# A change to a kernel

A Trainium2 kernel in Tile for eight cores. Each change is traced through the code before it is run; then its result is given, and at the end why.

## The inputs

From the reference program:

~~~python
kernel_name = 'mk_xattn_ffn_d1_seqx_r8_8fce42'
~~~

The reference program's inputs, by name, type and shape, before any split over the cores:

~~~text
x: bfloat16 [16, 128, 128]
ctx_1024: bfloat16 [16, 120, 128]
L0_xattn_Wq_c: bfloat16 [128, 128]
L0_xattn_bq_c: bfloat16 [128]
L0_xattn_Wk_s: bfloat16 [128, 128]
L0_xattn_bk_s: bfloat16 [128]
L0_xattn_Wv_s: bfloat16 [128, 128]
L0_xattn_bv_s: bfloat16 [128]
L0_xattn_Wq_s: bfloat16 [128, 128]
L0_xattn_bq_s: bfloat16 [128]
L0_xattn_Wk_c: bfloat16 [128, 128]
L0_xattn_bk_c: bfloat16 [128]
L0_xattn_Wv_c: bfloat16 [128, 128]
L0_xattn_bv_c: bfloat16 [128]
L0_xattn_Wg: bfloat16 [128, 256]
L0_xattn_bg: bfloat16 [128]
L0_ffn_gate_w: bfloat16 [128, 16]
L0_ffn_gate_b: bfloat16 [16]
L0_ffn_shared_wg: bfloat16 [128, 64]
L0_ffn_shared_wu: bfloat16 [128, 64]
L0_ffn_shared_wd: bfloat16 [64, 128]
L0_ffn_experts_wg: bfloat16 [16, 128, 64]
L0_ffn_experts_wu: bfloat16 [16, 128, 64]
L0_ffn_experts_wd: bfloat16 [16, 64, 128]
~~~

## The kernel

This version passes the check below. Parts that the changes do not touch are left out, as marked.

~~~python
import numpy as np
import ml_dtypes
from concourse import mybir, bass
from concourse.libnrt import PhysicalAddress, logical_to_physical_core_id, get_dma_mask_from_physical
ACT = mybir.ActivationFunctionType
ALU = mybir.AluOpType
AX = mybir.AxisListType
BF = mybir.dt.bfloat16
F32 = mybir.dt.float32
P = 128
L = 128
KC = 120
SC = float(1.0 / np.sqrt(128.0))
# ... lines 14 to 16 left out
def _interp_T():
    pos = (np.arange(L, dtype=np.float32) + 0.5) * np.float32(KC / L) - np.float32(0.5)
    pos = np.clip(pos, 0.0, KC - 1)
    lo = np.floor(pos).astype(np.int64)
    hi = np.minimum(lo + 1, KC - 1)
# ... lines 22 to 27 left out
def kernel(tc, ins, outs):
    nc = tc.nc
    V, S, T, G = nc.vector, nc.scalar, nc.tensor, nc.gpsimd
# ... lines 31 to 35 left out
    with tc.sbuf_pool(name="sb", bufs=1) as sb, tc.psum_pool(name="ps", bufs=1) as pp, \
            tc.manual_schedule(engines={ET.PE, ET.Activation, ET.DVE, ET.Pool, ET.SP}):
        PB = [pp.tile([P, 512], F32, tag=f"ps{i}", name=f"bank{i}") for i in range(8)]
        def st(shape, dt, name):
            return sb.tile(shape, dt, name=name)
        W, B = {}, {}
# ... lines 42 to 44 left out
        It = st([P, P], BF, "I")
        I = It[:]
        V.memset(It[:], 1.0)
        G.affine_select(out=It[:], in_=It[:], compare_op=ALU.is_equal, fill=0.0, base=0, pattern=[[-1, P]], channel_multiplier=1)
# ... lines 49 to 51 left out
        load(nc.sync, "X", ins["x"][:, :, :].rearrange("b l d -> l b d"), [P, 2, P], ld)
        load(nc.scalar, "C", ins["ctx_1024"][:, :, :].rearrange("b l d -> l b d"), [KC, 2, P], ld)
        X, C = [ld["X"][:, b, :] for b in range(2)], ld["C"]
        S.preload_act_table_set("exp_and_others")
        load(nc.gpsimd, "Wq_s", g("Wq_s")[:, :], [P, P], W)
        load(nc.gpsimd, "Wq_c", g("Wq_c")[:, :], [P, P], W)
        load(nc.gpsimd, "Wg", g("Wg")[:, :], [P, 256], W)
        load(nc.gpsimd, "Wv_c", g("Wv_c")[:, :], [P, P], W)
        load(nc.sync, "Wk_c", g("Wk_c")[:, :], [P, P], W)
        load(nc.sync, "bq_s", g("bq_s")[:].unsqueeze(1), [P, 1], B)
        load(nc.sync, "Wk_s", g("Wk_s")[:, :], [P, P], W)
        load(nc.sync, "bq_c", g("bq_c")[:].unsqueeze(1), [P, 1], B)
        load(nc.sync, "Wv_s", g("Wv_s")[:, :], [P, P], W)
        load(nc.sync, "MT", mt_d[0:KC, :], [KC, P], ld)
        load(nc.sync, "bv_c", g("bv_c")[:].unsqueeze(1), [P, 1], B)
        load(nc.sync, "bv_s", g("bv_s")[:].unsqueeze(1), [P, 1], B)
        load(nc.sync, "bg", g("bg")[:].unsqueeze(1), [P, 1], B)
        load(nc.sync, "WEG", f("experts_wg")[:, :, :].rearrange("e d i -> d e i"), [P, 16, 64], ld)
        load(nc.sync, "WEU", f("experts_wu")[:, :, :].rearrange("e d i -> d e i"), [P, 16, 64], ld)
        load(nc.sync, "GW", f("gate_w")[:, :], [P, 16], ld)
        load(nc.sync, "GB", f("gate_b")[:].unsqueeze(0), [1, 16], ld)
        load(nc.sync, "WSG", f("shared_wg")[:, :], [P, 64], ld)
        load(nc.sync, "WSU", f("shared_wu")[:, :], [P, 64], ld)
        load(nc.sync, "WED", f("experts_wd")[:, :, :].rearrange("e (i j) d -> (e i) j d", j=8), [P, 8, P], ld)
        ld["WSD"] = st([P, P], BF, "WSD")
        for b in range(2):
            nc.sync.dma_start(out=ld["WSD"][64 * b:64 * b + 64, :], in_=f("shared_wd")[:, :])
        MT, GW, GB, WSG, WSU, WSD, WED = (ld[k] for k in ("MT", "GW", "GB", "WSG", "WSU", "WSD", "WED"))
        wgf = ld["WEG"][:].rearrange("d e i -> d (e i)").rearrange("d (p j) -> d j p", j=8)
        wuf = ld["WEU"][:].rearrange("d e i -> d (e i)").rearrange("d (p j) -> d j p", j=8)
        mhalf = st([P, 1], F32, "mhalf")
        G.memset(mhalf[:], -0.5)
        stt = {}
        for n in range(2):
            for b in range(2):
                s = stt[n, b] = st([P, 9], F32, f"st{n}{b}")
                V.memset(s[:, 6:8], 0.0)
                V.memset(s[:, 8:9], 128.0 * 1e-5)
        ones = st([1, P], BF, "ones")
        V.memset(ones[:], 1.0)
        R = st([P, 5, P], BF, "R")
        V.tensor_scalar(R[:, 0, :], I, -1.0, None, op0=ALU.mult)
        V.tensor_copy(R[:, 2, :], I)
        V.tensor_copy(R[:, 3, :], I)
        IP = st([P, P], BF, "IP")
        V.tensor_copy(IP[:].rearrange("p (t h) -> p t h", t=2), I.rearrange("p (h t) -> p t h", t=2))
        mvs, rss = {}, {}
        def bn(n, b, src):
            V.bn_stats(stt[n, b][:, 0:6], src)
        def aggr(n, b):
            mvs[n, b] = st([P, 2], F32, f"mv{n}{b}")
            V.bn_aggr(mvs[n, b][:], stt[n, b][:])
        for n in range(2):
            for b in range(2):
                rss[n, b] = st([P, 1], F32, f"rs{n}{b}")
        def power(n, b):
            G.tensor_tensor(rss[n, b][:], mvs[n, b][:, 1:2], mhalf[:], op=ALU.pow)
        def ln_apply(n, b, dst, src):
            V.tensor_scalar(dst, src, mvs[n, b][:, 0:1], rss[n, b][:], op0=ALU.subtract, op1=ALU.mult)
        XN = [st([P, P], BF, f"XN{b}") for b in range(2)]
        XT = [st([P, P], BF, f"XT{b}") for b in range(2)]
        CT = st([P, 2, KC], BF, "CT")
        A = [st([P, P], BF, f"A{k}") for k in range(2)]
        U = st([P, 2], BF, "U")
        G1 = st([P, 2, KC], BF, "G1")
        G2 = st([P, 2, KC], BF, "G2")
        RV1 = st([P, 2, P], BF, "RV1")
        RV2 = st([P, 2, P], BF, "RV2")
        NM1, NM2 = ([st([n, 1], F32, f"nm{k}{b}") for b in range(2)] for k, n in ((1, P), (2, KC)))
        Z1, Z2 = ([st([n, 1], F32, f"z{k}{b}") for b in range(2)] for k, n in ((1, P), (2, KC)))
        E1, E2 = ([st([n, P + KC - n], BF, f"E{k}{b}") for b in range(2)] for k, n in ((1, P), (2, KC)))
        M1, M2 = ([st([n, P], BF, f"M{k}{b}") for b in range(2)] for k, n in ((1, P), (2, KC)))
        T1, T2 = ([st([n, P], BF, f"T{k}{b}") for b in range(2)] for k, n in ((1, KC), (2, P)))
        VV1, VV2 = ([st([n, 2, P], BF, f"VV{k}{b}") for b in range(2)] for k, n in ((1, KC), (2, P)))
        TH, GD, X1 = ([st([P, P], F32, f"{n}{b}") for b in range(2)] for n in ("TH", "GD", "X1"))
        XC, DG, XB, XHT, WB = ([st([P, P], BF, f"{n}{b}") for b in range(2)] for n in ("XC", "DG", "XB", "XHT", "WB"))
        th, wt = ([st([P, 16], F32, f"{n}{b}") for b in range(2)] for n in ("th", "wt"))
        m8 = [st([P, 8], F32, f"m8{b}") for b in range(2)]
        den = [st([P, 1], F32, f"den{b}") for b in range(2)]
        wn = [st([P, 16, 8], BF, f"wn{b}") for b in range(2)]
        bh = [(b, h) for b in range(2) for h in range(2)]
        sl, hub, hm, H = ({k: st([P, 4, P], BF, f"{n}{k[0]}{k[1]}") for k in bh} for n in ("sl", "hub", "hm", "H"))
        HS, ss = st([P, P], BF, "HS"), st([P, P], BF, "ss")
        O = [st([P, P], BF, f"O{b}") for b in range(2)]
        every = [st([64, 8, 2 * P], BF, f"every{b}") for b in range(2)]
# ... lines 137 to 163 stand in the diff
        S.copy(XT[0][:], xt0)
# ... lines 165 to 406 stand in the diff
            for arm in tc.SwitchCoreId([mybir.EngineType.Pool, mybir.EngineType.SP], n=128):
                rank = arm.logical % 8
                phys = [logical_to_physical_core_id(arm.logical - rank + r, arm.node_id_4, trn_type="TRN2") for r in range(8)]
                masks = [get_dma_mask_from_physical(p, phys[0]) for p in phys]
                pa = PhysicalAddress.from_phys(phys[0])
                for b in range(2):
                    for t in range(2):
                        cc.remote_dma(every[b][:, rank, P * t:P * t + P], O[b][64 * t:64 * t + 64, :], remote_sem=cc.sems[b], pid=pa.pnc, routing_id=pa.rid, dma_engine_mask=masks[rank])
                if rank == 0:
                    for b in range(2):
                        cc.wait_inc(cc.sems[b], 2 * sum(bin(m).count("1") for m in masks), acquire=[every[b][:]])
                        for q in range(0, 64, 32):
                            nc.sync.dma_start(out=out[:, :, :].rearrange("(r b) (h t) d -> b h r (t d)", b=2, t=2)[b, q:q + 32], in_=every[b][q:q + 32])
~~~

## The check

Each version is built for the chip and then run in the instruction-level simulator with its race detector on. The run must end, and the outputs must be finite and agree with the reference within bounds. A version can fail by a data race, a semaphore race, a deadlock, NaN or inf, wrong values, a read of memory that it has not written, or a refusal by the build. The simulator fills memory that was never written with NaN and refuses most reads of bytes that still belong to an earlier tile. Tile gives a tile its slot at its first write; tiles of one tag take their slots in the order in which the code first writes them, while other ready work may be reordered; a deadlock over slots is found when the kernel is built.

## Change 1, to the kernel above

~~~diff
--- before.py
+++ after.py
@@ -137,27 +137,27 @@
         def fill(z, n, cols=128):
             for _ in range(n):
                 T.matmul(z[:, 0:cols], I, FZ[:, 0:cols], start=True, stop=True)
-        bn(0, 0, X[0][:])
         fz = PB[0][:]
         fill(fz, 5, 512)
         cu = PB[1][0:P, 0:2 * KC].rearrange("p (a q) -> p a q", a=2)
         T.matmul(cu[:, 0, :], C[:, 0, :], I[0:KC, 0:KC], start=True, stop=True)
         T.matmul(cu[:, 1, :], C[:, 1, :], I[0:KC, 0:KC], start=True, stop=True)
         S.copy(CT[:], cu)
-        u = PB[2][0:P, 0:2]
-        T.matmul(u[:, 1:2], W["Wk_c"][:], B["bq_s"][:], start=True, stop=True)
-        a2 = PB[3][0:P, 0:P]
+        fill(fz, 2)
+        a2 = PB[2][0:P, 0:P]
         T.matmul(a2, W["Wq_s"][:], W["Wk_c"][:], start=True, stop=True)
+        bn(0, 0, X[0][:])
         S.mul(A[1][:], a2, SC)
-        S.mul(U[:, 1:2], u[:, 1:2], SC)
-        a1 = PB[4][0:P, 0:P]
+        a1 = PB[3][0:P, 0:P]
         T.matmul(a1, W["Wk_s"][:], W["Wq_c"][:], start=True, stop=True)
         aggr(0, 0)
         power(0, 0)
+        u = PB[4][0:P, 0:2]
+        T.matmul(u[:, 1:2], W["Wk_c"][:], B["bq_s"][:], start=True, stop=True)
         bn(0, 1, X[1][:])
-        S.mul(A[0][:], a1, SC)
         aggr(0, 1)
         ln_apply(0, 0, XN[0][:], X[0][:])
+        S.mul(A[0][:], a1, SC)
         xt0 = PB[5][0:P, 0:P]
         T.matmul(xt0, XN[0][:], I, start=True, stop=True)
         power(0, 1)
@@ -165,242 +165,246 @@
         g20 = PB[6][0:P, 0:KC]
         T.matmul(g20, A[1][:], CT[:, 0, :], start=True, stop=True)
         T.matmul(u[:, 0:1], W["Wk_s"][:], B["bq_c"][:], start=True, stop=True)
-        ln_apply(0, 1, XN[1][:], X[1][:])
+        S.mul(U[:, 0:1], u[:, 0:1], SC)
         wgt = PB[7][0:P, 0:2 * P].rearrange("p (a q) -> p a q", a=2)
         T.matmul(wgt[:, 0, :], W["Wg"][:, 0:P], I, start=True, stop=True)
         T.matmul(wgt[:, 1, :], W["Wg"][:, P:256], I, start=True, stop=True)
         g10 = PB[1][0:P, 0:KC]
         T.matmul(g10, A[0][:], CT[:, 0, :], start=True, stop=True)
-        V.tensor_copy(G1[:, 0, :], g10)
-        S.copy(G2[:, 0, :], g20)
-        S.mul(U[:, 0:1], u[:, 0:1], SC)
-        g11 = PB[3][0:P, 0:KC]
+        ln_apply(0, 1, XN[1][:], X[1][:])
+        g21 = PB[2][0:P, 0:KC]
+        T.matmul(g21, A[1][:], CT[:, 1, :], start=True, stop=True)
+        V.tensor_copy(G2[:, 0, :], g20)
+        xt1 = PB[3][0:P, 0:P]
+        T.matmul(xt1, XN[1][:], I, start=True, stop=True)
+        V.tensor_copy(R[:, 1:5:3, :], wgt)
+        S.mul(U[:, 1:2], u[:, 1:2], SC)
+        s20 = PB[5][0:KC, 0:P]
+        T.matmul(s20, U[:, 1:2].to_broadcast([P, KC]), XT[0][:], start=True, stop=False)
+        T.matmul(s20, G2[:, 0, :], XT[0][:], start=False, stop=True)
+        S.copy(G1[:, 0, :], g10)
+        g11 = PB[4][0:P, 0:KC]
         T.matmul(g11, A[0][:], CT[:, 1, :], start=True, stop=True)
-        S.copy(R[:, 1:5:3, :], wgt)
-        g21 = PB[4][0:P, 0:KC]
-        T.matmul(g21, A[1][:], CT[:, 1, :], start=True, stop=True)
-        V.tensor_copy(G2[:, 1, :], g21)
-        s20 = PB[5][0:KC, 0:P]
-        T.matmul(s20, G2[:, 0, :], XT[0][:], start=True, stop=False)
+        s10 = PB[6][0:P, 0:KC]
+        T.matmul(s10, U[:, 0:1].to_broadcast([P, P]), CT[:, 0, :], start=True, stop=False)
+        T.matmul(s10, XT[0][:], G1[:, 0, :], start=False, stop=True)
+        S.copy(XT[1][:], xt1)
         S.copy(G1[:, 1, :], g11)
-        T.matmul(s20, U[:, 1:2].to_broadcast([P, KC]), XT[0][:], start=False, stop=True)
-        xt1 = PB[6][0:P, 0:P]
-        T.matmul(xt1, XN[1][:], I, start=True, stop=True)
-        s10 = PB[2][0:P, 0:KC]
-        T.matmul(s10, XT[0][:], G1[:, 0, :], start=True, stop=False)
-        T.matmul(s10, U[:, 0:1].to_broadcast([P, P]), CT[:, 0, :], start=False, stop=True)
-        V.tensor_reduce(NM2[0][:], s20, axis=AX.X, op=ALU.max, negate=True)
+        rv2 = PB[1][0:P, 0:2 * P].rearrange("p (a q) -> p a q", a=2)
+        T.matmul(rv2, W["Wv_c"][:], R[:, 3:5, :], start=True, stop=True)
         with tc.collective(replica_groups=[list(range(8))], shared_outs=[every[0][:], every[1][:]], sems=2) as cc:
+            s11 = PB[7][0:P, 0:KC]
+            T.matmul(s11, U[:, 0:1].to_broadcast([P, P]), CT[:, 1, :], start=True, stop=False)
+            V.tensor_copy(G2[:, 1, :], g21)
+            V.tensor_reduce(NM2[0][:], s20, axis=AX.X, op=ALU.max, negate=True)
+            S.activation(E2[0][:], s20, ACT.Exp, bias=NM2[0][:], accum_out=Z2[0][:])
+            rv1 = PB[3][0:P, 0:2 * P].rearrange("p (a q) -> p a q", a=2)
+            T.matmul(rv1, W["Wv_s"][:], R[:, 0:2, :], start=True, stop=True)
             V.tensor_reduce(NM1[0][:], s10, axis=AX.X, op=ALU.max, negate=True)
-            S.copy(XT[1][:], xt1)
-            rv2 = PB[1][0:P, 0:2 * P].rearrange("p (a q) -> p a q", a=2)
-            T.matmul(rv2, W["Wv_c"][:], R[:, 3:5, :], start=True, stop=True)
+            s21 = PB[2][0:KC, 0:P]
+            T.matmul(s21, U[:, 1:2].to_broadcast([P, KC]), XT[1][:], start=True, stop=False)
+            T.matmul(s21, G2[:, 1, :], XT[1][:], start=False, stop=True)
+            S.activation(E1[0][:], s10, ACT.Exp, bias=NM1[0][:], accum_out=Z1[0][:])
+            T.matmul(s11, XT[1][:], G1[:, 1, :], start=False, stop=True)
             V.tensor_copy(RV2[:], rv2)
-            rv1 = PB[7][0:P, 0:2 * P].rearrange("p (a q) -> p a q", a=2)
-            T.matmul(rv1, W["Wv_s"][:], R[:, 0:2, :], start=True, stop=True)
-            S.activation(E2[0][:], s20, ACT.Exp, bias=NM2[0][:], accum_out=Z2[0][:])
-            S.activation(E1[0][:], s10, ACT.Exp, bias=NM1[0][:], accum_out=Z1[0][:])
-            fill(fz, 2)
-            s11 = PB[3][0:P, 0:KC]
-            T.matmul(s11, XT[1][:], G1[:, 1, :], start=True, stop=False)
-            s21 = PB[4][0:KC, 0:P]
-            T.matmul(s21, G2[:, 1, :], XT[1][:], start=True, stop=False)
             V.reciprocal(Z2[0][:], Z2[0][:])
-            T.matmul(s21, U[:, 1:2].to_broadcast([P, KC]), XT[1][:], start=False, stop=True)
             V.tensor_reduce(NM2[1][:], s21, axis=AX.X, op=ALU.max, negate=True)
-            T.matmul(s11, U[:, 0:1].to_broadcast([P, P]), CT[:, 1, :], start=False, stop=True)
-            S.copy(RV1[:], rv1)
-            v20 = PB[6][0:P, 0:2 * P].rearrange("p (a q) -> p a q", a=2)
+            v20 = PB[4][0:P, 0:2 * P].rearrange("p (a q) -> p a q", a=2)
             T.matmul(v20, XT[0][:], RV2[:], start=True, stop=True)
             F0 = PB[5][0:P, 0:3 * P].rearrange("p (a q) -> p a q", a=3)
             T.matmul(F0, B["bv_c"][:].to_broadcast([P, P]), R[:, 2:5, :], start=True, stop=True)
             T.matmul(F0[:, 0:3:2, :], B["bv_s"][:].to_broadcast([P, P]), R[:, 0:2, :], start=False, stop=False, skip_group_check=True)
             T.matmul(F0[:, 2, :], B["bg"][:].to_broadcast([P, P]), I, start=False, stop=False, skip_group_check=True)
             T.matmul(F0[:, 1, :], I, X[0][:], start=False, stop=False, skip_group_check=True)
+            S.copy(RV1[:], rv1)
             V.reciprocal(Z1[0][:], Z1[0][:])
+            V.tensor_reduce(NM1[1][:], s11, axis=AX.X, op=ALU.max, negate=True)
             G.tensor_tensor(M2[0][:], MT[:], Z2[0][:].to_broadcast([KC, P]), op=ALU.mult)
-            V.tensor_reduce(NM1[1][:], s11, axis=AX.X, op=ALU.max, negate=True)
+            t20 = PB[1][0:P, 0:P]
+            T.matmul(t20, E2[0][:], M2[0][:], start=True, stop=True)
+            S.activation(E2[1][:], s21, ACT.Exp, bias=NM2[1][:], accum_out=Z2[1][:])
+            v10 = PB[6][0:KC, 0:2 * P].rearrange("p (a q) -> p a q", a=2)
+            T.matmul(v10, CT[:, 0, :], RV1[:], start=True, stop=True)
             V.tensor_copy(VV2[0][:], v20)
+            v21 = PB[3][0:P, 0:2 * P].rearrange("p (a q) -> p a q", a=2)
+            T.matmul(v21, XT[1][:], RV2[:], start=True, stop=True)
             G.tensor_tensor(M1[0][:], I, Z1[0][:].to_broadcast([P, P]), op=ALU.mult)
-            S.activation(E2[1][:], s21, ACT.Exp, bias=NM2[1][:], accum_out=Z2[1][:])
+            t10 = PB[2][0:KC, 0:P]
+            T.matmul(t10, E1[0][:], M1[0][:], start=True, stop=True)
             V.reciprocal(Z2[1][:], Z2[1][:])
-            v10 = PB[1][0:KC, 0:2 * P].rearrange("p (a q) -> p a q", a=2)
-            T.matmul(v10, CT[:, 0, :], RV1[:], start=True, stop=True)
+            V.tensor_copy(T2[0][:], t20)
+            S.activation(E1[1][:], s11, ACT.Exp, bias=NM1[1][:], accum_out=Z1[1][:])
             S.copy(VV1[0][:], v10)
-            t20 = PB[2][0:P, 0:P]
-            T.matmul(t20, E2[0][:], M2[0][:], start=True, stop=True)
-            v21 = PB[7][0:P, 0:2 * P].rearrange("p (a q) -> p a q", a=2)
-            T.matmul(v21, XT[1][:], RV2[:], start=True, stop=True)
-            t10 = PB[4][0:KC, 0:P]
-            T.matmul(t10, E1[0][:], M1[0][:], start=True, stop=True)
             G.tensor_tensor(M2[1][:], MT[:], Z2[1][:].to_broadcast([KC, P]), op=ALU.mult)
-            v11 = PB[6][0:KC, 0:2 * P].rearrange("p (a q) -> p a q", a=2)
+            V.tensor_copy(T1[0][:], t10)
+            V.reciprocal(Z1[1][:], Z1[1][:])
+            v11 = PB[4][0:KC, 0:2 * P].rearrange("p (a q) -> p a q", a=2)
             T.matmul(v11, CT[:, 1, :], RV1[:], start=True, stop=True)
-            S.activation(E1[1][:], s11, ACT.Exp, bias=NM1[1][:], accum_out=Z1[1][:])
-            V.tensor_copy(T2[0][:], t20)
-            V.tensor_copy(T1[0][:], t10)
-            S.copy(VV2[1][:], v21)
             T.matmul(F0[:, 2, :], T2[0][:], VV2[0][:, 1, :], start=False, stop=False, skip_group_check=True)
             T.matmul(F0[:, 0:2, :], T2[0][:], VV2[0][:, 0, :].unsqueeze(1).to_broadcast([P, 2, P]), start=False, stop=False, skip_group_check=True)
             T.matmul(F0[:, 0:3:2, :], T1[0][:], VV1[0][:], start=False, stop=False, skip_group_check=True)
-            t21 = PB[2][0:P, 0:P]
+            t21 = PB[7][0:P, 0:P]
             T.matmul(t21, E2[1][:], M2[1][:], start=True, stop=True)
-            V.reciprocal(Z1[1][:], Z1[1][:])
-            F1 = PB[1][0:P, 0:3 * P].rearrange("p (a q) -> p a q", a=3)
+            V.tensor_scalar(M1[1][:], I, Z1[1][:], None, op0=ALU.mult)
+            fill(fz, 2)
+            S.copy(VV2[1][:], v21)
+            S.activation(TH[0][:], F0[:, 2, :], ACT.Tanh, scale=0.5)
+            t11 = PB[1][0:KC, 0:P]
+            T.matmul(t11, E1[1][:], M1[1][:], start=True, stop=True)
+            F1 = PB[2][0:P, 0:3 * P].rearrange("p (a q) -> p a q", a=3)
             T.matmul(F1, B["bv_c"][:].to_broadcast([P, P]), R[:, 2:5, :], start=True, stop=True)
             T.matmul(F1[:, 0:3:2, :], B["bv_s"][:].to_broadcast([P, P]), R[:, 0:2, :], start=False, stop=False, skip_group_check=True)
             T.matmul(F1[:, 2, :], B["bg"][:].to_broadcast([P, P]), I, start=False, stop=False, skip_group_check=True)
             T.matmul(F1[:, 1, :], I, X[1][:], start=False, stop=False, skip_group_check=True)
-            V.tensor_scalar(M1[1][:], I, Z1[1][:], None, op0=ALU.mult)
-            S.activation(TH[0][:], F0[:, 2, :], ACT.Tanh, scale=0.5)
+            S.copy(VV1[1][:], v11)
             V.tensor_copy(T2[1][:], t21)
+            S.copy(T1[1][:], t11)
+            T.matmul(F1[:, 2, :], T2[1][:], VV2[1][:, 1, :], start=False, stop=False, skip_group_check=True)
+            T.matmul(F1[:, 0:2, :], T2[1][:], VV2[1][:, 0, :].unsqueeze(1).to_broadcast([P, 2, P]), start=False, stop=False, skip_group_check=True)
+            T.matmul(F1[:, 0:3:2, :], T1[1][:], VV1[1][:], start=False, stop=False, skip_group_check=True)
+            fill(fz, 2)
             V.scalar_tensor_tensor(GD[0][:], TH[0][:], 1.0, F0[:, 0, :], op0=ALU.add, op1=ALU.mult)
-            t11 = PB[4][0:KC, 0:P]
-            T.matmul(t11, E1[1][:], M1[1][:], start=True, stop=True)
             V.scalar_tensor_tensor(X1[0][:], GD[0][:], -0.5, F0[:, 1, :], op0=ALU.mult, op1=ALU.add)
             bn(1, 0, X1[0][:])
-            S.copy(VV1[1][:], v11)
-            fill(fz, 2)
             aggr(1, 0)
-            T.matmul(F1[:, 2, :], T2[1][:], VV2[1][:, 1, :], start=False, stop=False, skip_group_check=True)
-            T.matmul(F1[:, 0:2, :], T2[1][:], VV2[1][:, 0, :].unsqueeze(1).to_broadcast([P, 2, P]), start=False, stop=False, skip_group_check=True)
-            S.copy(T1[1][:], t11)
-            T.matmul(F1[:, 0:3:2, :], T1[1][:], VV1[1][:], start=False, stop=False, skip_group_check=True)
+            power(1, 0)
             S.activation(TH[1][:], F1[:, 2, :], ACT.Tanh, scale=0.5)
-            fy = PB[3][:]
+            V.scalar_tensor_tensor(GD[1][:], TH[1][:], 1.0, F1[:, 0, :], op0=ALU.add, op1=ALU.mult)
+            fy = PB[0][:]
             fill(fy, 4, 512)
-            power(1, 0)
-            V.scalar_tensor_tensor(GD[1][:], TH[1][:], 1.0, F1[:, 0, :], op0=ALU.add, op1=ALU.mult)
-            fill(fz, 2)
             V.tensor_scalar(XC[0][:], X1[0][:], mvs[1, 0][:, 0:1], None, op0=ALU.subtract)
             V.scalar_tensor_tensor(X1[1][:], GD[1][:], -0.5, F1[:, 1, :], op0=ALU.mult, op1=ALU.add)
             lg = PB[0][0:P, 0:2 * 16].rearrange("p (a q) -> p a q", a=2)
             T.matmul(lg, ones[:], GB[:].unsqueeze(1).to_broadcast([1, 2, 16]), start=True, stop=True)
             V.tensor_scalar(DG[0][:], IP[:], rss[1, 0][:], None, op0=ALU.mult)
             bn(1, 1, X1[1][:])
-            G.tensor_copy(XB[0][:], X1[0][:])
-            aggr(1, 1)
-            V.tensor_scalar(XC[1][:], X1[1][:], mvs[1, 1][:, 0:1], None, op0=ALU.subtract)
-            lh = PB[3][0:P, 0:2 * 16].rearrange("p (a q) -> p a q", a=2)
+            lh = PB[6][0:P, 0:2 * 16].rearrange("p (a q) -> p a q", a=2)
             T.matmul(lh, ones[:], GB[:].unsqueeze(1).to_broadcast([1, 2, 16]), start=True, stop=True)
-            xh0 = PB[7][0:P, 0:P]
+            S.preload_act_table_set("silu_and_others")
+            xh0 = PB[3][0:P, 0:P]
             T.matmul(xh0, XC[0][:], DG[0][:], start=True, stop=True)
-            V.tensor_copy(XB[1][:], X1[1][:])
-            power(1, 1)
-            S.preload_act_table_set("silu_and_others")
             S.copy(XHT[0][:], xh0)
             T.matmul(lh[:, 0, :], XHT[0][:], GW[:], start=False, stop=True, skip_group_check=True)
             T.matmul(lg[:, 0, :], XHT[0][:], GW[:], start=False, stop=True, skip_group_check=True)
             S.activation(th[0][:], lh[:, 0, :], ACT.Tanh, scale=0.5)
+            aggr(1, 1)
+            V.tensor_scalar(XC[1][:], X1[1][:], mvs[1, 1][:, 0:1], None, op0=ALU.subtract)
+            up000 = PB[7][0:P, 0:2 * P].rearrange("p (a q) -> p a q", a=2)
+            T.matmul(up000[:, 0, :], wgf[:, 0, :], XHT[0][:], start=True, stop=True)
+            T.matmul(up000[:, 1, :], wgf[:, 1, :], XHT[0][:], start=True, stop=True)
+            S.activation(sl[0, 0][:, 0:2, :], up000, ACT.Silu)
+            up002 = PB[4][0:P, 0:2 * P].rearrange("p (a q) -> p a q", a=2)
+            T.matmul(up002[:, 0, :], wgf[:, 2, :], XHT[0][:], start=True, stop=True)
+            T.matmul(up002[:, 1, :], wgf[:, 3, :], XHT[0][:], start=True, stop=True)
             V.max(m8[0][:], lg[:, 0, :])
-            V.tensor_scalar(DG[1][:], IP[:], rss[1, 1][:], None, op0=ALU.mult)
-            G.tensor_scalar(th[0][:], th[0][:], 1.0, None, op0=ALU.add)
-            V.scalar_tensor_tensor(wt[0][:], lg[:, 0, :], m8[0][:, 1:2], th[0][:], op0=ALU.is_ge, op1=ALU.mult, accum_out=den[0][:])
-            V.reciprocal(den[0][:], den[0][:])
-            G.tensor_tensor(wn[0][:], wt[0][:].unsqueeze(2).to_broadcast([P, 16, 8]), den[0][:].unsqueeze(2).to_broadcast([P, 16, 8]), op=ALU.mult)
-            up001 = PB[2][0:P, 0:4 * P].rearrange("p (a q) -> p a q", a=4)
+            up001 = PB[1][0:P, 0:4 * P].rearrange("p (a q) -> p a q", a=4)
             T.matmul(up001[:, 0, :], wgf[:, 4, :], XHT[0][:], start=True, stop=True)
             T.matmul(up001[:, 1, :], wgf[:, 5, :], XHT[0][:], start=True, stop=True)
             T.matmul(up001[:, 2, :], wgf[:, 6, :], XHT[0][:], start=True, stop=True)
             T.matmul(up001[:, 3, :], wgf[:, 7, :], XHT[0][:], start=True, stop=True)
-            up101 = PB[6][0:P, 0:4 * P].rearrange("p (a q) -> p a q", a=4)
+            power(1, 1)
+            V.tensor_scalar(DG[1][:], IP[:], rss[1, 1][:], None, op0=ALU.mult)
+            up100 = PB[5][0:P, 0:2 * P].rearrange("p (a q) -> p a q", a=2)
+            T.matmul(up100[:, 0, :], wuf[:, 0, :], XHT[0][:], start=True, stop=True)
+            T.matmul(up100[:, 1, :], wuf[:, 1, :], XHT[0][:], start=True, stop=True)
+            xh1 = PB[2][0:P, 0:P]
+            T.matmul(xh1, XC[1][:], DG[1][:], start=True, stop=True)
+            up102 = PB[3][0:P, 0:2 * P].rearrange("p (a q) -> p a q", a=2)
+            T.matmul(up102[:, 0, :], wuf[:, 2, :], XHT[0][:], start=True, stop=True)
+            T.matmul(up102[:, 1, :], wuf[:, 3, :], XHT[0][:], start=True, stop=True)
+            S.activation(sl[0, 0][:, 2:4, :], up002, ACT.Silu)
+            G.tensor_scalar(th[0][:], th[0][:], 1.0, None, op0=ALU.add)
+            G.tensor_copy(XB[0][:], X1[0][:])
+            S.copy(XHT[1][:], xh1)
+            up101 = PB[7][0:P, 0:4 * P].rearrange("p (a q) -> p a q", a=4)
             T.matmul(up101[:, 0, :], wuf[:, 4, :], XHT[0][:], start=True, stop=True)
             T.matmul(up101[:, 1, :], wuf[:, 5, :], XHT[0][:], start=True, stop=True)
             T.matmul(up101[:, 2, :], wuf[:, 6, :], XHT[0][:], start=True, stop=True)
             T.matmul(up101[:, 3, :], wuf[:, 7, :], XHT[0][:], start=True, stop=True)
-            xh1 = PB[4][0:P, 0:P]
-            T.matmul(xh1, XC[1][:], DG[1][:], start=True, stop=True)
+            T.matmul(lh[:, 1, :], XHT[1][:], GW[:], start=False, stop=True, skip_group_check=True)
+            V.scalar_tensor_tensor(wt[0][:], lg[:, 0, :], m8[0][:, 1:2], th[0][:], op0=ALU.is_ge, op1=ALU.mult, accum_out=den[0][:])
+            V.reciprocal(den[0][:], den[0][:])
+            T.matmul(lg[:, 1, :], XHT[1][:], GW[:], start=False, stop=True, skip_group_check=True)
             S.activation(sl[0, 1][:], up001, ACT.Silu)
-            up000 = PB[5][0:P, 0:4 * P].rearrange("p (a q) -> p a q", a=4)
-            T.matmul(up000[:, 0, :], wgf[:, 0, :], XHT[0][:], start=True, stop=True)
-            T.matmul(up000[:, 1, :], wgf[:, 1, :], XHT[0][:], start=True, stop=True)
-            T.matmul(up000[:, 2, :], wgf[:, 2, :], XHT[0][:], start=True, stop=True)
-            T.matmul(up000[:, 3, :], wgf[:, 3, :], XHT[0][:], start=True, stop=True)
-            S.copy(XHT[1][:], xh1)
-            up100 = PB[1][0:P, 0:4 * P].rearrange("p (a q) -> p a q", a=4)
-            T.matmul(up100[:, 0, :], wuf[:, 0, :], XHT[0][:], start=True, stop=True)
-            T.matmul(up100[:, 1, :], wuf[:, 1, :], XHT[0][:], start=True, stop=True)
-            T.matmul(up100[:, 2, :], wuf[:, 2, :], XHT[0][:], start=True, stop=True)
-            T.matmul(up100[:, 3, :], wuf[:, 3, :], XHT[0][:], start=True, stop=True)
-            T.matmul(lg[:, 1, :], XHT[1][:], GW[:], start=False, stop=True, skip_group_check=True)
-            V.tensor_tensor(hm[0, 1][:], sl[0, 1][:], up101, op=ALU.mult)
-            V.max(m8[1][:], lg[:, 1, :])
-            T.matmul(lh[:, 1, :], XHT[1][:], GW[:], start=False, stop=True, skip_group_check=True)
-            hs = PB[7][0:P, 0:2 * P].rearrange("p (a q) -> p a q", a=2)
+            G.tensor_tensor(wn[0][:], wt[0][:].unsqueeze(2).to_broadcast([P, 16, 8]), den[0][:].unsqueeze(2).to_broadcast([P, 16, 8]), op=ALU.mult)
+            S.activation(th[1][:], lh[:, 1, :], ACT.Tanh, scale=0.5)
+            V.tensor_tensor(hm[0, 0][:, 0:2, :], sl[0, 0][:, 0:2, :], up100, op=ALU.mult)
+            hs = PB[4][0:P, 0:2 * P].rearrange("p (a q) -> p a q", a=2)
             T.matmul(hs[0:64, 0, :], WSG[:], XHT[0][:], start=True, stop=True)
             T.matmul(hs[64:128, 0, :], WSG[:], XHT[1][:], start=True, stop=True)
             T.matmul(hs[0:64, 1, :], WSU[:], XHT[0][:], start=True, stop=True)
             T.matmul(hs[64:128, 1, :], WSU[:], XHT[1][:], start=True, stop=True)
-            S.activation(sl[0, 0][:], up000, ACT.Silu)
-            S.activation(th[1][:], lh[:, 1, :], ACT.Tanh, scale=0.5)
-            V.tensor_tensor(hm[0, 0][:], sl[0, 0][:], up100, op=ALU.mult)
-            G.tensor_scalar(th[1][:], th[1][:], 1.0, None, op0=ALU.add)
-            V.scalar_tensor_tensor(wt[1][:], lg[:, 1, :], m8[1][:, 1:2], th[1][:], op0=ALU.is_ge, op1=ALU.mult, accum_out=den[1][:])
+            G.tensor_copy(XB[1][:], X1[1][:])
             wb0 = PB[2][0:P, 0:P]
             T.matmul(wb0, wn[0][:].rearrange("p e i -> p (e i)"), I, start=True, stop=True)
-            S.activation(ss[:], hs[:, 0, :], ACT.Silu)
-            up011 = PB[4][0:P, 0:4 * P].rearrange("p (a q) -> p a q", a=4)
+            up011 = PB[5][0:P, 0:4 * P].rearrange("p (a q) -> p a q", a=4)
             T.matmul(up011[:, 0, :], wgf[:, 4, :], XHT[1][:], start=True, stop=True)
             T.matmul(up011[:, 1, :], wgf[:, 5, :], XHT[1][:], start=True, stop=True)
             T.matmul(up011[:, 2, :], wgf[:, 6, :], XHT[1][:], start=True, stop=True)
             T.matmul(up011[:, 3, :], wgf[:, 7, :], XHT[1][:], start=True, stop=True)
-            up110 = PB[5][0:P, 0:4 * P].rearrange("p (a q) -> p a q", a=4)
+            up010 = PB[1][0:P, 0:4 * P].rearrange("p (a q) -> p a q", a=4)
+            T.matmul(up010[:, 0, :], wgf[:, 0, :], XHT[1][:], start=True, stop=True)
+            T.matmul(up010[:, 1, :], wgf[:, 1, :], XHT[1][:], start=True, stop=True)
+            T.matmul(up010[:, 2, :], wgf[:, 2, :], XHT[1][:], start=True, stop=True)
+            T.matmul(up010[:, 3, :], wgf[:, 3, :], XHT[1][:], start=True, stop=True)
+            V.tensor_tensor(hm[0, 0][:, 2:4, :], sl[0, 0][:, 2:4, :], up102, op=ALU.mult)
+            V.max(m8[1][:], lg[:, 1, :])
+            up111 = PB[6][0:P, 0:4 * P].rearrange("p (a q) -> p a q", a=4)
+            T.matmul(up111[:, 0, :], wuf[:, 4, :], XHT[1][:], start=True, stop=True)
+            T.matmul(up111[:, 1, :], wuf[:, 5, :], XHT[1][:], start=True, stop=True)
+            T.matmul(up111[:, 2, :], wuf[:, 6, :], XHT[1][:], start=True, stop=True)
+            T.matmul(up111[:, 3, :], wuf[:, 7, :], XHT[1][:], start=True, stop=True)
+            V.tensor_tensor(hm[0, 1][:], sl[0, 1][:], up101, op=ALU.mult)
+            up110 = PB[3][0:P, 0:4 * P].rearrange("p (a q) -> p a q", a=4)
             T.matmul(up110[:, 0, :], wuf[:, 0, :], XHT[1][:], start=True, stop=True)
             T.matmul(up110[:, 1, :], wuf[:, 1, :], XHT[1][:], start=True, stop=True)
             T.matmul(up110[:, 2, :], wuf[:, 2, :], XHT[1][:], start=True, stop=True)
             T.matmul(up110[:, 3, :], wuf[:, 3, :], XHT[1][:], start=True, stop=True)
-            S.copy(WB[0][:], wb0)
-            S.activation(sl[1, 1][:], up011, ACT.Silu)
-            y0 = PB[3][0:P, 0:P]
+            S.activation(ss[:], hs[:, 0, :], ACT.Silu)
+            G.tensor_scalar(th[1][:], th[1][:], 1.0, None, op0=ALU.add)
+            y0 = PB[7][0:P, 0:P]
             T.matmul(y0, IP[:], XB[0][:], start=True, stop=False)
             T.matmul(y0, DG[0][:], XC[0][:], start=False, stop=False)
-            S.copy(hub[1, 0][:], up110)
+            V.scalar_tensor_tensor(wt[1][:], lg[:, 1, :], m8[1][:, 1:2], th[1][:], op0=ALU.is_ge, op1=ALU.mult, accum_out=den[1][:])
             V.tensor_tensor(HS[:], ss[:], hs[:, 1, :], op=ALU.mult)
-            G.tensor_tensor(H[0, 1][:, 0:2, :], hm[0, 1][:, 0:2, :], WB[0][:].unsqueeze(1).to_broadcast([P, 2, P]), op=ALU.mult)
+            S.copy(WB[0][:], wb0)
+            y1 = PB[2][0:P, 0:P]
+            T.matmul(y1, IP[:], XB[1][:], start=True, stop=False)
+            T.matmul(y1, DG[1][:], XC[1][:], start=False, stop=False)
+            G.tensor_tensor(H[0, 0][:, 2:4, :], hm[0, 0][:, 2:4, :], WB[0][:].unsqueeze(1).to_broadcast([P, 2, P]), op=ALU.mult)
             V.reciprocal(den[1][:], den[1][:])
             G.tensor_tensor(wn[1][:], wt[1][:].unsqueeze(2).to_broadcast([P, 16, 8]), den[1][:].unsqueeze(2).to_broadcast([P, 16, 8]), op=ALU.mult)
-            up010 = PB[6][0:P, 0:4 * P].rearrange("p (a q) -> p a q", a=4)
-            T.matmul(up010[:, 0, :], wgf[:, 0, :], XHT[1][:], start=True, stop=True)
-            T.matmul(up010[:, 1, :], wgf[:, 1, :], XHT[1][:], start=True, stop=True)
-            T.matmul(up010[:, 2, :], wgf[:, 2, :], XHT[1][:], start=True, stop=True)
-            T.matmul(up010[:, 3, :], wgf[:, 3, :], XHT[1][:], start=True, stop=True)
+            T.matmul(y0, H[0, 0][:, 2, :], WED[:, 2, :], start=False, stop=False)
+            T.matmul(y0, H[0, 0][:, 3, :], WED[:, 3, :], start=False, stop=False)
+            V.tensor_tensor(H[0, 1][:], hm[0, 1][:], WB[0][:].unsqueeze(1).to_broadcast([P, 4, P]), op=ALU.mult)
+            T.matmul(y0, HS[0:64, :], WSD[0:64, :], start=False, stop=False)
+            wb1 = PB[0][0:P, 0:P]
+            T.matmul(wb1, wn[1][:].rearrange("p e i -> p (e i)"), I, start=True, stop=True)
+            S.activation(sl[1, 1][:], up011, ACT.Silu)
+            V.tensor_tensor(hm[1, 1][:], sl[1, 1][:], up111, op=ALU.mult)
             S.activation(sl[1, 0][:], up010, ACT.Silu)
-            up111 = PB[2][0:P, 0:4 * P].rearrange("p (a q) -> p a q", a=4)
-            T.matmul(up111[:, 0, :], wuf[:, 4, :], XHT[1][:], start=True, stop=True)
-            T.matmul(up111[:, 1, :], wuf[:, 5, :], XHT[1][:], start=True, stop=True)
-            T.matmul(up111[:, 2, :], wuf[:, 6, :], XHT[1][:], start=True, stop=True)
-            T.matmul(up111[:, 3, :], wuf[:, 7, :], XHT[1][:], start=True, stop=True)
-            V.tensor_tensor(H[0, 0][:], hm[0, 0][:], WB[0][:].unsqueeze(1).to_broadcast([P, 4, P]), op=ALU.mult)
+            S.copy(hub[1, 0][:, 0:4, :], up110)
+            G.tensor_tensor(H[0, 0][:, 0:2, :], hm[0, 0][:, 0:2, :], WB[0][:].unsqueeze(1).to_broadcast([P, 2, P]), op=ALU.mult)
+            V.tensor_tensor(hm[1, 0][:], sl[1, 0][:], hub[1, 0][:], op=ALU.mult)
+            T.matmul(y1, HS[64:128, :], WSD[64:128, :], start=False, stop=False)
+            S.copy(WB[1][:], wb1)
             T.matmul(y0, H[0, 1][:, 0, :], WED[:, 4, :], start=False, stop=False)
             T.matmul(y0, H[0, 1][:, 1, :], WED[:, 5, :], start=False, stop=False)
-            wb1 = PB[1][0:P, 0:P]
-            T.matmul(wb1, wn[1][:].rearrange("p e i -> p (e i)"), I, start=True, stop=True)
-            T.matmul(y0, HS[0:64, :], WSD[0:64, :], start=False, stop=False)
-            T.matmul(y0, H[0, 0][:, 2, :], WED[:, 2, :], start=False, stop=False)
-            T.matmul(y0, H[0, 0][:, 3, :], WED[:, 3, :], start=False, stop=False)
-            V.tensor_tensor(hm[1, 1][:], sl[1, 1][:], up111, op=ALU.mult)
-            S.copy(WB[1][:], wb1)
-            V.tensor_tensor(hm[1, 0][:], sl[1, 0][:], hub[1, 0][:], op=ALU.mult)
+            T.matmul(y0, H[0, 1][:, 2, :], WED[:, 6, :], start=False, stop=False)
+            T.matmul(y0, H[0, 1][:, 3, :], WED[:, 7, :], start=False, stop=False)
             T.matmul(y0, H[0, 0][:, 0, :], WED[:, 0, :], start=False, stop=False)
-            T.matmul(y0, H[0, 0][:, 1, :], WED[:, 1, :], start=False, stop=False)
+            T.matmul(y0, H[0, 0][:, 1, :], WED[:, 1, :], start=False, stop=True)
+            S.copy(O[0][:], y0)
             V.tensor_tensor(H[1, 1][:, 0:2, :], hm[1, 1][:, 0:2, :], WB[1][:].unsqueeze(1).to_broadcast([P, 2, P]), op=ALU.mult)
-            G.tensor_tensor(H[0, 1][:, 2:4, :], hm[0, 1][:, 2:4, :], WB[0][:].unsqueeze(1).to_broadcast([P, 2, P]), op=ALU.mult)
-            T.matmul(y0, H[0, 1][:, 2, :], WED[:, 6, :], start=False, stop=False)
-            T.matmul(y0, H[0, 1][:, 3, :], WED[:, 7, :], start=False, stop=True)
             V.tensor_tensor(H[1, 0][:, 0:2, :], hm[1, 0][:, 0:2, :], WB[1][:].unsqueeze(1).to_broadcast([P, 2, P]), op=ALU.mult)
-            V.tensor_tensor(H[1, 0][:, 2:4, :], hm[1, 0][:, 2:4, :], WB[1][:].unsqueeze(1).to_broadcast([P, 2, P]), op=ALU.mult)
-            y1 = PB[0][0:P, 0:P]
-            T.matmul(y1, IP[:], XB[1][:], start=True, stop=False)
-            T.matmul(y1, DG[1][:], XC[1][:], start=False, stop=False)
-            T.matmul(y1, HS[64:128, :], WSD[64:128, :], start=False, stop=False)
-            G.tensor_tensor(H[1, 1][:, 2:4, :], hm[1, 1][:, 2:4, :], WB[1][:].unsqueeze(1).to_broadcast([P, 2, P]), op=ALU.mult)
             T.matmul(y1, H[1, 1][:, 0, :], WED[:, 4, :], start=False, stop=False)
             T.matmul(y1, H[1, 1][:, 1, :], WED[:, 5, :], start=False, stop=False)
-            S.copy(O[0][:], y0)
             T.matmul(y1, H[1, 0][:, 0, :], WED[:, 0, :], start=False, stop=False)
             T.matmul(y1, H[1, 0][:, 1, :], WED[:, 1, :], start=False, stop=False)
+            G.tensor_tensor(H[1, 1][:, 2:4, :], hm[1, 1][:, 2:4, :], WB[1][:].unsqueeze(1).to_broadcast([P, 2, P]), op=ALU.mult)
             T.matmul(y1, H[1, 1][:, 2, :], WED[:, 6, :], start=False, stop=False)
             T.matmul(y1, H[1, 1][:, 3, :], WED[:, 7, :], start=False, stop=False)
+            V.tensor_tensor(H[1, 0][:, 2:4, :], hm[1, 0][:, 2:4, :], WB[1][:].unsqueeze(1).to_broadcast([P, 2, P]), op=ALU.mult)
             T.matmul(y1, H[1, 0][:, 2, :], WED[:, 2, :], start=False, stop=False)
             T.matmul(y1, H[1, 0][:, 3, :], WED[:, 3, :], start=False, stop=True)
             S.copy(O[1][:], y1)
~~~

### Trace

1. The hunks, in order.
 - Hunk 1: bn(0,0) moves later, a `fill(fz, 2)` is added, `a2` moves to bank 2, `a1` to bank 3, `u` to bank 4, and `S.mul(A[0][:], a1, SC)` moves after `ln_apply(0, 0, ...)`.
 - Hunk 2, attention: g21, xt1, g11, s20, s10, s11, s21, rv1, rv2, v*, t*, F1 get other banks; the U-matmul opens each score group; the copies to G1, G2, R change engine; the collective's `with` line now precedes s11.
 - Hunk 2, second half: `fy` moves to bank 0, `lh` to bank 6; up000/up100 split into two-column pieces up000, up002, up100, up102; the other up*, hs, wb*, y* get other banks; the order of H products and y matmuls changes.

2. The order model. `tc.manual_schedule` names all five engines, so the code order is each engine's order. Tile derives cross-engine waits from that order. The main hazards left are a bank rewritten in code order before its last reader, and a read ahead of its writer. A cycle of waits would need an edge pointing backwards in code, and derived edges all point forwards.

3. Banks 1 to 4, early. Does a new value destroy one still needed?
 - Bank 1: cu, read by `S.copy(CT[:], cu)`; then g10, read by `S.copy(G1[:, 0, :], g10)`; then rv2. Each reader precedes the next writer.
 - Bank 2: a2, read by S.mul A[1]; then g21, read by `V.tensor_copy(G2[:, 1, :], g21)`; then s21.
 - Bank 3: a1, read by S.mul A[0]; xt1, read by S.copy XT[1]; rv1.
 - Bank 4: u, then g11. Both `S.mul(U[:, 0:1]` and `S.mul(U[:, 1:2]` come above g11. All close.

4. In bank 4, u[:,1:2] is written first, then u[:,0:1] with start=True. Does the second start erase column 1? The Trainium skill's page on PSUM says first_mm clears bits, not data, and nothing accumulates into column 1 later. The value survives until U[:,1:2] is read.

5. Score groups. s20 (bank 5) follows xt0, already copied to XT[0]; its opener needs U[:,1:2], written just above, and its second matmul needs G2[:,0,:], copied above. s10 (bank 6) follows g20, read by that G2 copy; it uses U[:,0:1] and G1[:,0,:], both earlier.
 s11 (bank 7) follows wgt, read by `V.tensor_copy(R[:, 1:5:3, :], wgt)`. It opens with stop=False and closes several lines later. Does another start hit bank 7 between? The matmuls between are rv1 in bank 3 and s21 in bank 2, so no bit of s11 is cleared. G1[:,1,:] and XT[1] are written before the close. The shapes agree: the U broadcast is [P,KC] for s20 and [P,P] for s10.

6. Rest of attention, banks in turn.
 - Bank 1: rv2, read to RV2; t20, read to T2[0]; t11, read to T1[1].
 - Bank 2: s21, read by NM2[1] and E2[1]; t10, read to T1[0]; F1.
 - Bank 3: rv1, read to RV1; v21, read to VV2[1].
 - Bank 4: v20, read to VV2[0]; v11, read to VV1[1].
 - Bank 5: s20, read by NM2[0] and E2[0]; F0.
 - Bank 6: s10, read by NM1[0] and E1[0]; v10, read to VV1[0].
 - Bank 7: s11, read by NM1[1] and E1[1]; t21, read to T2[1].
 Every reader stands above the next writer. F0 opens with one start over 384 columns and no other start enters bank 5 before X1[0] is read; F1 likewise owns bank 2 until X1[1].

7. SBUF first reads. Z2[0] is reciprocated after its E2[0], M2[0] follows; Z1[0] the same. `V.reciprocal(Z1[1][:], ...)` stands after E1[1] and before M1[1]. T2[0], VV2[0], T1[0], VV1[0] are all written before F0's last three matmuls; F1's four inputs also. For norms, aggr(0,0), power(0,0), ln_apply and aggr(0,1), power(0,1), ln_apply keep their order.

8. Bank 0. `fy = PB[0][:]` with four fills comes before lg. Does a later fill clear lg's bits? No fill stands below that line. lg opens with the ones-matmul over 32 columns, then both halves add with start=False. The next start in bank 0 is wb1, below `V.max(m8[1]...)` and wt[1], the last lg readers. lh in bank 6 is opened once; up111 there follows both Tanh reads of lh.

9. FFN banks.
 - Bank 1: up001, silu; up010, silu.
 - Bank 2: xh1, copied to XHT[1]; wb0, copied to WB[0]; y1.
 - Bank 3: xh0, copied; up102, read by hm[0,0][2:4]; up110, copied to hub.
 - Bank 4: up002, silu; hs, read by ss and HS.
 - Bank 5: up100, read by hm[0,0][0:2]; up011.
 - Bank 7: up000, silu; up101, read by hm[0,1]; y0.
 All readers precede. Is y1 opened while wb0 is unread? `S.copy(WB[0][:], wb0)` stands directly above y1, so it is not.

10. The split halves: up000 uses wgf 0,1, up002 uses 2,3; up100 uses wuf 0,1, up102 uses 2,3. sl and hm slices 0:2 and 2:4 match. y0 takes H[0,0] 0..3 with WED 0..3, H[0,1] 0..3 with WED 4..7, and HS[0:64]; stop is on the last. y1 takes H[1,1] with 4..7, H[1,0] with 0..3, and HS[64:128]. No term is lost or doubled, and each H slice is written above its matmul.

11. Engine legality and row tiles. The Pool operations read th, wt, hm, WB, X1 and other tiles, all SBUF; no Pool line names a bank. Vector lines with PSUM have one PSUM tensor each. HS[0:64] and HS[64:128] use different row tiles, but the first writes bank 7 and the second bank 2. That avoids the same-bank collision which the Trainium skill's page on PSUM gives for different row tiles.

12. Router and tail. power(1,0) precedes DG[0], power(1,1) precedes DG[1]; `th` gets +1 before each wt; den is inverted before wn. Tanh follows the silu preload in both versions, with the table choice left to the loads; on this point the printed lines show no new function after the preload. The collective's `every` buffers are untouched before the remote writes, and O[0], O[1] are copied before them. No tile was added, so space is unchanged.

13. Weighing. The riskiest new access is y1 opening in bank 2 after wb0, closed by `S.copy(WB[0][:], wb0)`; next is s11 held open in bank 7, closed by the absence of another start there. No reader precedes its writer. The forecast is a pass.

Verdict before the run: it passes the check (chance of passing: 92 in 100).

### Result

The version passed the check.

## Why change 1 passed

A near version read memory that it had not written, or went out of bounds:

~~~text
concourse.bass_interp.WorkerFailure: Worker process crashed during simulation: 1 (exit code 1), 2 (exit code 1), 3 (exit code 1), 4 (exit code 1), 5 (exit code 1), 6 (exit code 1), 7 (exit code 1), 8 (exit code 1)
Worker 1 raised RuntimeError: Attempt to read data for psum tensor bank4_106 (id: 5) accessed memory that's uninitialized
(The other workers' errors are in this exception's `raised`, and on stderr.)
~~~

From that version to this one:

~~~diff
--- before.py
+++ after.py
@@ -163,8 +163,8 @@
         power(0, 1)
         S.copy(XT[0][:], xt0)
-        S.mul(U[:, 0:1], u[:, 0:1], SC)
         g20 = PB[6][0:P, 0:KC]
         T.matmul(g20, A[1][:], CT[:, 0, :], start=True, stop=True)
         T.matmul(u[:, 0:1], W["Wk_s"][:], B["bq_c"][:], start=True, stop=True)
+        S.mul(U[:, 0:1], u[:, 0:1], SC)
         wgt = PB[7][0:P, 0:2 * P].rearrange("p (a q) -> p a q", a=2)
         T.matmul(wgt[:, 0, :], W["Wg"][:, 0:P], I, start=True, stop=True)
~~~

The change moves `u` from bank 2 to bank 4 and rearranges its producers and readers. The weak place is column 0. `T.matmul(u[:, 1:2], ...)` stands early and fills only column 1; column 0 is filled only by `T.matmul(u[:, 0:1], W["Wk_s"][:], B["bq_c"][:], start=True, stop=True)`, after g20. In the passing version `S.mul(U[:, 0:1], u[:, 0:1], SC)` stands directly below that matmul, so the read depends on the write.

The near version differs only in having that `S.mul` above g20 and above the matmul. No earlier printed line writes column 0 of bank 4: the fills go to bank 0 and cu, a2 and a1 to banks 1, 2 and 3. A read placed before its writer gets no dependency on it, and the message reports an uninitialized read of `bank4_106`. It names no instruction, but the two versions differ in this one statement alone, and it reads bank 4, so this `S.mul` is the reader.

The rule, from the code and the message, is that a producer must precede its reader in code order. The later start leaves column 1 intact: the Trainium skill's PSUM page says first_mm clears bits, not data. What the near version would read on a chip is not run.

The trace in hindsight. The forecast was right, but the deciding line was not examined on its own. Step 3 checked that both U copies precede g11, and step 4 that column 1 survives the second start. Whether `S.mul(U[:, 0:1]` follows the column 0 matmul was never tested explicitly; only step 13's "No reader precedes its writer" covers it.

Step 1 has false words. "s20" is listed among values that "get other banks", but it is in bank 5 before and after. "rv2" is listed there too, but it is in bank 1 before and after. "wb*" likewise: wb0 is in bank 2 in both, and only wb1 moves, from 1 to 0. "the collective's `with` line now precedes s11" is no change: it preceded s11 before. "the copies to G1, G2, R change engine" is too wide: the copies to `G1[:, 0, :]`, `G2[:, 0, :]` and R do, while `G1[:, 1, :]` stays on the Scalar engine and `G2[:, 1, :]` on the Vector engine.

The pass agrees with step 2's ordering model for this run; that model rested on reading `tc.manual_schedule`.

To carry over. When a reordering gives a PSUM tile a fresh bank and fills its columns by separate matmuls, check for each column that its own matmul stands above the first read of that column, as well as that old readers precede the bank's next writer.
